# Selective state-space block, then top-two Kronecker-expert feed-forward, in fp32

A Trainium2 kernel in raw Bass, and a series of changes to it. Each change is traced through the code, then its result is given.

The kernel walks eight segments of 512 positions. Every engine runs nine passes through `passes`: pass i does, up to pass 7, the state-space part of segment i and, from pass 1 on, the feed-forward part of segment i-1, interleaved call by call. In the feed-forward part Pool weights the tokens into `xp` and their hidden values into `hs`, PE multiplies them with expert tables at register-held offsets, Scalar copies PSUM into `t1` and `t2`, and DVE adds the results into `xir`. SP moves segments through `x1_scratch` and `x2_scratch`. Semaphores counted up over all passes order the engines and guard the two-slot buffers and the PSUM banks.

## The inputs

The reference program's inputs, by name, type and shape:

~~~text
L0_attn_x: float32 [4, 1024, 128]
L0_attn_in_proj_w: float32 [644, 128]
L0_attn_conv_w: float32 [384, 4]
L0_attn_conv_b: float32 [384]
L0_attn_dt_bias: float32 [4]
L0_attn_lambda_base: float32 [4, 32]
L0_attn_theta_base: float32 [4, 32]
L0_attn_theta_w1: float32 [128, 48]
L0_attn_theta_w2: float32 [48, 128]
L0_attn_viscosity_eta: float32 [4, 32]
L0_attn_D: float32 [4]
L0_attn_norm_w: float32 [256]
L0_attn_out_proj_w: float32 [128, 256]
L0_ffn_W_up: float32 [64, 1024]
L0_ffn_A_up: float32 [64, 64, 32]
L0_ffn_B_up: float32 [64, 64, 32]
L0_ffn_scale_up: float32 [1]
L0_ffn_bias_up: float32 [4096]
L0_ffn_W_down: float32 [64, 4096]
L0_ffn_A_down: float32 [64, 32, 64]
L0_ffn_B_down: float32 [64, 32, 64]
L0_ffn_scale_down: float32 [1]
L0_ffn_bias_down: float32 [1024]
~~~

## The kernel

This version passes the check below. Parts that the changes do not touch are left out, as marked.

~~~python
import math
from contextlib import ExitStack
import numpy as np
import concourse.bass as bass
from concourse import mybir
FP32 = mybir.dt.float32
I32 = mybir.dt.int32
U32 = mybir.dt.uint32
ALU = mybir.AluOpType
ACT = mybir.ActivationFunctionType
AX = mybir.AxisListType
P = 128
BATCH, LENGTH, DM = 4, 1024, 128
DI = 256
HEADS, HD = 4, 64
NK = 32
LORA = 48
TAPS = 4
CHUNK = 64
SEG = 512
NSEG = BATCH * LENGTH // SEG
TILES = SEG // P
NC = SEG // CHUNK
MID = CHUNK // 2 - 1
LIMIT = 30.0
EPS = 1e-5
TWO_PI_HI = 6.28125
TWO_PI_LO = 2 * math.pi - 6.28125
ROUND = 12582912.0
PI_SAFE = 3.1415925
E = 64
D1 = D2 = 32
F1 = F2 = 64
TOK = SEG * DM // (D1 * D2)
RPT = D1 * D2 // DM
GRP = 8
UNIT = GRP // 2
NG = TOK // GRP
NU = TOK // UNIT
NW = 2 * DI + 2 * 2 * NK + HEADS
C_Z, C_X, C_BC, C_DT = 0, DI, 2 * DI, 2 * DI + 4 * NK
def block_kernel(nc, x, w_in, conv_w, conv_b, dt_bias, lam_base, th_base, th_w1, th_w2, eta, d_skip,
# ... lines 43 to 45 left out
    with ctx:
        def sb(name, shape, dt=FP32):
            return ctx.enter_context(nc.sbuf_tensor(name, shape, dt))
        def sem(name):
            return ctx.enter_context(nc.semaphore(name))
# ... lines 51 to 125 left out
        BLK = 3 * NC + 2 * SEG
# ... lines 127 to 162 left out
        bank = [ctx.enter_context(nc.psum_tensor(f"bank{n}", [P, 512], FP32)) for n in range(8)]
# ... lines 164 to 180 left out
        def apart(eng):
            eng.sem_inc(s["passed"], 1)
# ... lines 183 to 198 left out
        PAIRS = ((0, 0), (0, 1), (1, 0), (1, 1))
        def passes(eng, one_pass):
            one_pass(0, True, False)
            with eng.Fori(1, NSEG) as i:
                one_pass(i, True, True)
            one_pass(NSEG, False, True)
        @block.sync
        def _(sp):
# ... lines 207 to 211 left out
            sp.dma_start(xin[:], x[0:SEG, :].rearrange("(c p) d -> p c d", p=P)).then_inc(s["x_in"], 16)
            sp.dma_start(tab[0:D1], a_up).then_inc(s["weights"], 16)
            sp.dma_start(tab[D1:2 * D1], b_up).then_inc(s["weights"], 16)
            sp.dma_start(tab[F1:2 * F1, :, 0:D1], a_down).then_inc(s["weights"], 16)
            sp.dma_start(tab[F1:2 * F1, :, D1:2 * D1], b_down).then_inc(s["weights"], 16)
            sp.dma_start(wdn[0:F1], w_down[:, 0:F2 // 2]).then_inc(s["weights"], 16)
            sp.dma_start(wdn[F1:2 * F1], w_down[:, F2 // 2:]).then_inc(s["weights"], 16)
            general = General(sp, "sp")
            def ssm(i):
                sp.wait_ge(s["xc"], i * 3 + 3)
                for h in range(2):
                    for a, (first, second) in enumerate(((0, 0), (NK, NK), (2 * NK, 3 * NK), (3 * NK, 2 * NK))):
                        for r, src in ((0, first), (NK, second)):
                            to = h * 2 * NK + r
                            sp.dma_start(cbr[to:to + NK, a, :], cv[src:src + NK, 2, :]).then_inc(s["rep_bc"], 16)
# ... lines 227 to 235 left out
                with general.taken():
                    n = general.before()
                    sp.wait_ge(s["gen_src_in"], n + 1)
                    for q in range(2):
                        if q == 1:
                            sp.wait_ge(s["gen_done"], n * 2 + 1)
                        for h in range(2):
                            for r in range(2):
                                src, to = (2 * q + h) * NK, h * 2 * NK + r * NK
                                for a, array in enumerate((gen_src[:, 0], cs, sn, gen_src[:, 1])):
                                    sp.dma_start(gen_st[to:to + NK, a], array[src:src + NK, :])\
                                        .then_inc(s["gen_dma"], 16)
                    general.count()
                here = i * SEG
                sp.wait_ge(s["x1r"], i * TILES + TILES)
                sp.dma_start(x1_scratch[bass.ds(here, SEG), :].rearrange("(c p) d -> p c d", p=P), x1[:])\
                    .then_inc(s["scr"], 16)
                sp.dma_start(xin[:], x[bass.ds(here + SEG, SEG), :].rearrange("(c p) d -> p c d", p=P))\
                    .then_inc(s["x_in"], 16)
                sp.wait_ge(s["xn2"], i * TILES + TILES)
                sp.dma_start(x2_scratch[bass.ds(here, SEG), :].rearrange("(c p) d -> p c d", p=P), xn[:])\
                    .then_inc(s["scr"], 16)
            def result(j):
                sp.wait_ge(s["out_sb"], j * NG + NG)
                sp.dma_start(out[bass.ds(j * SEG, SEG), :].rearrange("(n r) (q j) -> (r q) n j", r=RPT, j=D2),
                             xir[0:D1]).then_inc(s["stored"], 16)
                sp.wait_ge(s["stored"], j * 16 + 16)
            def tokens(i):
                here = i * SEG
                sp.wait_ge(s["scr"], i * 32 + 32)
                sp.dma_start(xir[D1:2 * D1], x2_scratch[bass.ds(here, SEG), :]
                             .rearrange("(n r) (q j) -> (r q) n j", r=RPT, j=D2)).then_inc(s["xi_in"], 16)
                sp.dma_start(xir[0:D1], x1_scratch[bass.ds(here, SEG), :]
                             .rearrange("(n r) (q j) -> (r q) n j", r=RPT, j=D2)).then_inc(s["xr_in"], 16)
            def one_pass(i, ssm_part, ffn_part):
                if ssm_part:
# ... lines 272 to 274 left out
                if ssm_part:
                    tokens(i)
            passes(sp, one_pass)
            sp.wait_ge(s["stored"], 16 * NSEG)
            sp.wait_ge(s["x_in"], 16 * (NSEG + 1))
            sp.wait_ge(s["scr"], 32 * NSEG)
        @block.gpsimd
        def _(pool):
# ... lines 283 to 314 left out
            G = nc.gpsimd
# ... lines 316 to 330 left out
            def second_cos(i):
                pool.wait_ge(s["sincos"], i * 2 + 2)
                pool.wait_ge(s["expd"], i * 4 + 2)
                apart(pool)
                alone(G.tensor_tensor(ec[:, BLK + 2 * SEG:BLK + 3 * SEG], em, cs, ALU.mult), s["sum2"], i + 1)
            def norms(i):
                step = Steps(pool, s["pl"], i, 1)
                pool.wait_ge(s["rmsin"], i + 1)
                alone(G.tensor_tensor(rstd[:], mv[:, :, 0], minus_half[:], ALU.pow), s["rms"], i + 1)
                pool.wait_ge(s["var2"], i + 1)
                apart(pool)
                step(G.tensor_copy(rstd[:], mv[:, :, 1]))
                alone(G.tensor_tensor(rstd[:], rstd[:], minus_half[:], ALU.pow), s["rstd2"], i + 1)
                step.done()
            def weighted(j, groups):
                for g in groups:
# ... lines 347 to 350 left out
                    if g >= 2:
                        pool.wait_ge(s["t1_ps"], j * NU + 2 * (g - 1))
                    n = slice(g * GRP, (g + 1) * GRP)
                    alone(G.tensor_tensor(xp[0:D1, g % 2], xir[D1:2 * D1, n].unsqueeze(2).to_broadcast([D1, GRP, 2, D2]),
                                          pb[D1:2 * D1, 0, n].unsqueeze(3).to_broadcast([D1, GRP, 2, D2]), ALU.mult),
                          s["xp_in"], j * NG + g + 1)
            def weighted_hidden(j, groups):
                for g in groups:
                    if g == 0:
                        pool.wait_ge(s["drows_in"], j * 2 + 2)
                        apart(pool)
                    if g >= 2:
                        pool.wait_ge(s["t2_ps"], j * NG + g - 1)
                    n = slice(g * GRP, (g + 1) * GRP)
                    for half in range(2):
                        f = slice(half * (F2 // 2), (half + 1) * (F2 // 2))
                        rows = slice(half * F1, (half + 1) * F1)
                        alone(G.tensor_tensor(hs[F1:2 * F1, g % 2, :, :, f],
                                              hh[rows, n].unsqueeze(2).to_broadcast([F1, GRP, 2, F2 // 2]),
                                              pb[rows, 1, n].unsqueeze(3).to_broadcast([F1, GRP, 2, F2 // 2]),
                                              ALU.mult), s["hs_in"], j * 2 * NG + 2 * g + half + 1)
            def residual(j):
                pool.wait_ge(s["xr_in"], j * 16 + 16)
                apart(pool)
                alone(G.tensor_tensor(xir[0:D1], xir[0:D1], bias_d[:, :].unsqueeze(1).to_broadcast([D1, TOK, D2]),
                                      ALU.add), s["xrb"], j + 1)
            def one_pass(i, ssm_part, ffn_part):
# ... lines 378 to 380 left out
                if ffn_part:
                    weighted(i - 1, range(0, 5))
                if ssm_part:
                    pool.wait_ge(s["dtheta"], i + 1)
                    alone(G.tensor_tensor(rr[:, :], th[:, :], th[:, :], ALU.mult), s["thsq"], i + 1)
                if ffn_part:
                    weighted(i - 1, range(5, NG))
                if ssm_part:
                    turned_queries(i)
                    second_cos(i)
                if ffn_part:
                    residual(i - 1)
                    weighted_hidden(i - 1, range(NG))
                if ssm_part:
                    norms(i)
            passes(pool, one_pass)
        @block.scalar
        def _(act):
            act.wait_ge(s["consts"], 20)
            act.wait_ge(s["selfs"], 14)
            A = nc.scalar
            def projections(i):
                act.wait_ge(s["xnT_ps"], i + 1)
                A.activation(xnT[:], bank[0][:], ACT.Copy).then_inc(s["xnT"], 1)
                act.wait_ge(s["w1_ps"], i + 1)
                A.activation(lo[0:LORA, :], bank[1][0:LORA, :], ACT.Tanh).then_inc(s["lora"], 1)
                act.wait_ge(s["tails"], i + 1)
                for a, b in enumerate((3, 0, 1)):
                    act.wait_ge(s["xbc_ps"], i * 3 + a + 1)
                    A.activation(xpre[:, a, TAPS - 1:], bank[b][:], ACT.Copy).then_inc(s["xpre_in"], 1)
                for a, b in enumerate((3, 0)):
                    act.wait_ge(s["z_ps"], i * 2 + a + 1)
                    A.activation(zs[:, a, :], bank[b][:], ACT.Silu).then_inc(s["zsilu"], 1)
            def softplus(i):
                act.wait_ge(s["softneg"], i + 1)
                A.activation(dts[:, 2, :], dts[:, 1, :], ACT.Exp).then_inc(s["softexp"], 1)
                act.wait_ge(s["soft1p"], i + 1)
                A.activation(dts[:, 4, :], dts[:, 3, :], ACT.Ln).then_inc(s["softln"], 1)
# ... lines 419 to 431 left out
            def end_keys(i):
                for q in range(2):
                    act.wait_ge(s["bt_ps"], i * 2 + q + 1)
                    for par in range(2):
                        for h in range(2):
                            A.activation(
                                bt[h * CHUNK:(h + 1) * CHUNK, q].rearrange("p (c two) n -> p c two n", two=2)[:, :, par, :],
                                bank[1 + q][par * CHUNK:(par + 1) * CHUNK, :]
                                .rearrange("p (c h n) -> p c h n", c=TILES, h=2)[:, :, h, :],
                                ACT.Copy).then_inc(s["btc"], 1)
            def squares(i):
                for q in range(2):
                    act.wait_ge(s["gated"], i * 2 + q + 1)
                    A.activation(gq[:, q, :], gg[:, q, :], ACT.Square).then_inc(s["gsq"], 1)
            def second_norm(i):
                act.wait_ge(s["x2T_ps"], i + 1)
                A.activation(xnT[:], bank[3][:], ACT.Copy).then_inc(s["x2T"], 1)
            def up_probs(i):
                act.wait_ge(s["diff"], i + 1)
                A.activation(pr[:, 1:2], pr[:, 0:1], ACT.Exp).then_inc(s["pexp"], 1)
            def up(j, units):
                for u in units:
                    act.wait_ge(s["t1_ps"], j * NU + u + 1)
                    if u >= 2:
                        act.wait_ge(s["h_ps"], j * NU + u - 1)
                    A.activation(t1[D1:2 * D1, u % 2].rearrange("p n k f -> p (n k f)"), bank[4 + u % 2][0:D2, :],
                                 ACT.Copy).then_inc(s["t1_in"], 1)
            def gelu(j, groups):
                for g in groups:
                    act.wait_ge(s["hpre_in"], j * NG + g + 1)
                    for half in range(2):
                        f = slice(half * (F2 // 2), (half + 1) * (F2 // 2))
                        A.activation(hh[half * F1:(half + 1) * F1, g * GRP:(g + 1) * GRP], hpre[:, g % 2, :, f],
                                     ACT.Gelu).then_inc(s["h_in"], 1)
            def down_probs(j):
                act.wait_ge(s["ddiff"], j + 1)
                A.activation(pr[:, 1:2], pr[:, 0:1], ACT.Exp).then_inc(s["dpexp"], 1)
            def down(j, groups):
                for g in groups:
                    act.wait_ge(s["t2_ps"], j * NG + g + 1)
                    if g >= 2:
                        act.wait_ge(s["y2_ps"], j * NG + g - 1)
                    A.activation(t2[F1:2 * F1, g % 2].rearrange("p n k f -> p (n k f)"), bank[4 + g % 2][0:F2, :],
                                 ACT.Copy).then_inc(s["t2_in"], 1)
            def one_pass(i, ssm_part, ffn_part):
# ... lines 477 to 501 left out
                    turns(i)
                if ffn_part:
                    gelu(j, (3, 4))
                    up(j, (12, 13))
                    gelu(j, (5,))
                    up(j, (14, 15))
                    gelu(j, (6, 7))
                    down_probs(j)
                    down(j, (0, 1))
                if ssm_part:
                    end_keys(i)
                if ffn_part:
                    down(j, (2, 3, 4))
                if ssm_part:
                    squares(i)
                if ffn_part:
                    down(j, (5, 6))
                if ssm_part:
                    second_norm(i)
                if ffn_part:
                    down(j, (7,))
                if ssm_part:
                    up_probs(i)
            passes(act, one_pass)
        @block.vector
        def _(dve):
            dve.wait_ge(s["weights"], 16 * 24)
            dve.wait_ge(s["consts"], 20)
            dve.wait_ge(s["selfs"], 14)
            V = nc.vector
            for q in range(2):
                V.tensor_scalar(wout[:, q], wout[:, q], nw[:, q:q + 1], None, ALU.mult).then_inc(s["weights"], 1)
            def top2(step, i, layer, logits, ps):
                diff, pexp, probs, row_ps, rows_in = (s[n] for n in (
                    ("diff", "pexp", "probs", "row_ps", "rows_in"),
                    ("ddiff", "dpexp", "dprobs", "drow_ps", "drows_in"))[layer])
                step(V.tensor_copy(lg[:], logits))
                apart(dve)
                step(V.max(top[:], lg[:]))
                apart(dve)
                step(V.max_index(topi[:], top[:], lg[:]))
                step(V.tensor_scalar(pr[:, 6:8], topi[:, 0:2], float(F1), None, ALU.mult))
                V.tensor_tensor(pr[:, 0:1], top[:, 1:2], top[:, 0:1], ALU.subtract).then_inc(diff, 1)
                dve.wait_ge(pexp, i + 1)
                step(V.tensor_scalar(pr[:, 2:3], pr[:, 1:2], 1.0, None, ALU.add))
                step(V.reciprocal(pr[:, 4:5], pr[:, 2:3]))
                V.tensor_tensor(pr[:, 5:6], pr[:, 4:5], pr[:, 1:2], ALU.mult).then_inc(probs, 1)
                dve.wait_ge(row_ps, i + 1)
                V.tensor_copy(offs[:, layer].rearrange("p n k -> p k n"),
                              ps[0:1, 128:128 + 2 * TOK].rearrange("p (k n) -> p k n", k=2)).then_inc(rows_in, 1)
                V.tensor_copy(pb[:, layer].rearrange("p n k -> p k n"),
                              ps[:, 256:256 + 2 * TOK].rearrange("p (k n) -> p k n", k=2)).then_inc(rows_in, 1)
            def reduce_angle(step, ang_, k_):
# ... lines 555 to 558 left out
            def layernorm_stats(step, src, name, i):
                for c in range(TILES):
                    ins = V.bn_stats(stats[:, c], src[:, c])
                    if c < TILES - 1:
                        ins.then_inc(s["dv"], 1)
                        step.n += 1
                    else:
                        step(ins)
                for c in range(TILES):
                    apart(dve)
                    step(V.bn_aggr(mv[:, c], stats[:, c]))
                V.tensor_scalar(mv[:, :, 1], mv[:, :, 1], EPS, None, ALU.add).then_inc(s[name], 1)
            general = General(dve, "dve")
            def first_norm(step, i, first):
                dve.wait_ge(s["x_in"], i * 16 + 16)
                V.tensor_scalar(xpre[:, :, 0:TAPS - 1], xpre[:, :, SEG:], flags[:, bass.ds(i, 1)], None, ALU.mult)\
                    .then_inc(s["tails"], 1)
                layernorm_stats(step, xin, "var1", i)
                dve.wait_ge(s["rstd1"], i + 1)
                if not first:
                    dve.wait_ge(s["scr"], i * 32)
                for c in range(TILES):
                    V.tensor_scalar(xn[:, c], xin[:, c], mv[:, c, 0:1], rstd[:, c:c + 1], ALU.subtract, ALU.mult)\
                        .then_inc(s["xn1"], 1)
            def softplus(step, i):
                dve.wait_ge(s["dt_ps"], i + 1)
                step(V.tensor_tensor(dts[:, 0].rearrange("p (c h) -> p c h", h=HEADS),
                                     bank[2][:, 0:TILES * HEADS].rearrange("p (c h) -> p c h", h=HEADS),
                                     dtb[:, :].unsqueeze(1).to_broadcast([P, TILES, HEADS]), ALU.add))
                V.scalar_tensor_tensor(dts[:, 1], dts[:, 0], -1.0, dts[:, 0], ALU.mult, ALU.min).then_inc(s["softneg"], 1)
                dve.wait_ge(s["softexp"], i + 1)
                V.tensor_scalar(dts[:, 3], dts[:, 2], 1.0, None, ALU.add).then_inc(s["soft1p"], 1)
                dve.wait_ge(s["soft1p"], i + 1)
# ... lines 592 to 604 left out
            def conv(step, i, a):
                dve.wait_ge(s["xpre_in"], i * 3 + a + 1)
                step(V.tensor_scalar(cv[:, a], xpre[:, a, 0:SEG], cw[:, a, 0:1], cb[:, a:a + 1], ALU.mult, ALU.add))
                for k in range(1, TAPS):
                    ins = V.scalar_tensor_tensor(cv[:, a], xpre[:, a, k:k + SEG], cw[:, a, k:k + 1], cv[:, a],
                                                 ALU.mult, ALU.add)
                    if k < TAPS - 1:
                        step(ins)
                    else:
                        ins.then_inc(s["conv"], 1)
# ... lines 615 to 632 left out
            def phases(step, i):
                step(V.tensor_scalar(phi[:, 0:1], phi[:, NC:NC + 1], flags[:, bass.ds(i, 1)], None, ALU.mult))
                angc = ang[:, :].rearrange("p (c n) -> p c n", n=CHUNK)
                step(V.tensor_copy(ksm[:, 0], angc[:, :, CHUNK - 1]))
# ... lines 637 to 661 left out
            def turned(step, i):
                dve.wait_ge(s["sincos"], i * 2 + 2)
                dve.wait_ge(s["expd"], i * 4 + 4)
                for at_, e_, t_ in ((3 * NC, ep, cs), (3 * NC + SEG, ep, sn), (BLK, em, cs), (BLK + SEG, em, sn)):
                    ins = V.tensor_tensor(ec[:, at_:at_ + SEG], e_, t_, ALU.mult)
                    if at_ < BLK + SEG:
                        step(ins)
                    else:
# ... lines 670 to 682 left out
            def general_path(step, i):
                general.read_flag(i)
                with general.taken():
# ... lines 686 to 689 left out
                    for q in range(2):
# ... lines 691 to 700 left out
                        with dve.Fori(0, HD) as p:
                            at_p = n * (2 * HD) + q * HD + p
                            loop = Steps(dve, s["gen_loop"], at_p, 3)
                            V.tensor_copy(sel[:, 0].rearrange("p (h k) -> p h k", h=2),
                                          ident[:].rearrange("p (h w) -> p h w", h=2)[:, :, bass.ds(p, 1)]
                                          .to_broadcast([P, 2, 2 * NK])).then_inc(s["gen_sel"], 1)
                            V.tensor_copy(sel[:, 1], pick[:, bass.ds(p * -1 + HD, P)]).then_inc(s["gen_sel"], 1)
                            dve.wait_ge(s["gen_x_ps"], at_p + 1)
                            loop(V.tensor_tensor(gen_p, bank[1][:], keys, ALU.mult))
# ... lines 710 to 718 left out
            def queries_keys(step, i):
                b_re = cbr[:, 0].rearrange("p (c n) -> p c n", n=CHUNK)[:, :, CHUNK - 1]
                b_im = cbr[:, 1].rearrange("p (c n) -> p c n", n=CHUNK)[:, :, CHUNK - 1]
                step(V.tensor_scalar(bend[:], b_re, im_sign[:, 0:1], None, ALU.mult))
                def chunked(a):
                    return a.rearrange("p (c n) -> p c n", n=CHUNK)
                for q in range(2):
                    cosp, sinp = (st[:, q, 3 * NC + n * SEG:3 * NC + (n + 1) * SEG] for n in range(2))
                    keys_, others = (st[:, q, BLK + n * SEG:BLK + (n + 1) * SEG] for n in range(2))
                    step(V.tensor_tensor(chunked(k2[:, q]), chunked(keys_),
                                         bend[:].unsqueeze(2).to_broadcast([P, NC, CHUNK]), ALU.mult))
                    step(V.tensor_tensor(chunked(tmp[:]), chunked(others),
                                         b_im.unsqueeze(2).to_broadcast([P, NC, CHUNK]), ALU.mult))
                    V.tensor_tensor(k2[:, q], k2[:, q], tmp[:], ALU.add).then_inc(s["k2r"], 1)
                    dve.wait_ge(s["k2r"], i * 2 + q + 1)
                    step(V.tensor_tensor(c1[:, q], cbq[:, 0], cosp, ALU.mult))
                    step(V.tensor_tensor(tmp[:], cbq[:, 1], sinp, ALU.mult))
                    V.tensor_tensor(c1[:, q], c1[:, q], tmp[:], ALU.add).then_inc(s["q1"], 1)
                    dve.wait_ge(s["q1"], i * 2 + q + 1)
                    step(V.scalar_tensor_tensor(c2[:, q], cbr[:, 2], im_sign[:, 0:1], cosp, ALU.mult, ALU.mult))
                    step(V.tensor_tensor(tmp[:], cbr[:, 3], sinp, ALU.mult))
                    V.tensor_tensor(c2[:, q], c2[:, q], tmp[:], ALU.subtract).then_inc(s["q2"], 1)
                    if q == 0:
                        dve.wait_ge(s["q2"], i * 2 + 1)
                for q in range(2):
                    step(V.tensor_scalar(state[:, q], state[:, q], flags[:, bass.ds(i, 1)], None, ALU.mult))
            def chunks(step, i):
                for q in range(2):
                    dve.wait_ge(s["g_ps"], i * 2 + q + 1)
                    V.tensor_tensor(gs[:, q], bank[(3, 0)[q]][:].rearrange("p (c n) -> p c n", n=CHUNK),
                                    causal_ok[:, :].unsqueeze(1).to_broadcast([P, NC, CHUNK]), ALU.mult)\
                        .then_inc(s["gsm"], 1)
                for q in range(2):
                    emid, gend, rho = (st[:, q, n * NC:(n + 1) * NC] for n in range(3))
                    step(V.tensor_tensor(fdec[:, q, 0, 0:NC - 1], gend[:, 0:NC - 1], emid[:, 1:NC], ALU.mult))
                    step(V.tensor_tensor(fdec[:, q, 1, 0:NC - 1], fdec[:, q, 0, 0:NC - 1], rho[:, 1:NC], ALU.mult))
                    step(V.tensor_scalar(ss[:, q, 0], state[:, q], emid[:, 0:1], None, ALU.mult))
                dve.wait_ge(s["u_ps"], i * 2 + 2)
                uq = [bank[1], bank[2]]
                for c in range(NC):
                    for q in range(2):
                        u = uq[q][:, c * HD:(c + 1) * HD]
                        if c == 0:
                            rho0 = st[:, q, 2 * NC:2 * NC + 1]
                            ins = V.scalar_tensor_tensor(vv[:, q, 0], ss[:, q, 0], rho0, u, ALU.mult, ALU.add)
                        else:
                            ins = V.scalar_tensor_tensor(vv[:, q, c], vv[:, q, c - 1], fdec[:, q, 1, c - 1:c], u,
                                                         ALU.mult, ALU.add)
                        step(ins)
                for q in range(2):
                    V.tensor_tensor(ss[:, q, 1:NC], vv[:, q, 0:NC - 1],
                                    fdec[:, q, 0, 0:NC - 1].unsqueeze(2).to_broadcast([P, NC - 1, HD]), ALU.mult)\
                        .then_inc(s["states"], 1)
                    step(V.tensor_scalar(state[:, q], vv[:, q, NC - 1], st[:, q, 2 * NC - 1:2 * NC],
                                         None, ALU.mult))
            def gated(step, i):
                dve.wait_ge(s["zsilu"], i * 2 + 2)
                for q in range(2):
                    dve.wait_ge(s["y_ps"], i * 2 + q + 1)
                    apart(dve)
                    with general.taken():
                        n = general.before()
                        V.tensor_tensor(bank[(3, 0)[q]][:], bank[(3, 0)[q]][:], gen_y[:, q], ALU.add)\
                            .then_inc(s["gen_add"], 1)
                        dve.wait_ge(s["gen_add"], n * 2 + q + 1)
                        apart(dve)
                        if q == 1:
                            general.count()
                    step(V.scalar_tensor_tensor(tmp[:], cv[:, q], dsk[:, q:q + 1], bank[(3, 0)[q]][:], ALU.mult, ALU.add))
                    V.tensor_tensor(gg[:, q], tmp[:], zs[:, q], ALU.mult).then_inc(s["gated"], 1)
                    if q == 0:
                        dve.wait_ge(s["gated"], i * 2 + 1)
            def residual(i):
                dve.wait_ge(s["o_ps"], i + 1)
                V.tensor_scalar(mv[:, :, 0], bank[1][:, 0:TILES], 1.0 / DI, EPS, ALU.mult, ALU.add)\
                    .then_inc(s["rmsin"], 1)
                dve.wait_ge(s["rms"], i + 1)
                for c in range(TILES):
                    V.scalar_tensor_tensor(x1[:, c], bank[2][:, c * DM:(c + 1) * DM], rstd[:, c:c + 1], xin[:, c],
                                           ALU.mult, ALU.add).then_inc(s["x1r"], 1)
            def second_norm(step, i):
                dve.wait_ge(s["x1r"], i * TILES + TILES)
                layernorm_stats(step, x1, "var2", i)
                dve.wait_ge(s["rstd2"], i + 1)
                for c in range(TILES):
                    V.tensor_scalar(xn[:, c], x1[:, c], mv[:, c, 0:1], rstd[:, c:c + 1], ALU.subtract, ALU.mult)\
                        .then_inc(s["xn2"], 1)
            def hidden(j, g):
                dve.wait_ge(s["h_ps"], j * NU + 2 * g + 2)
                if g >= 2:
                    dve.wait_ge(s["h_in"], j * 2 * NG + 2 * (g - 1))
                V.scalar_tensor_tensor(hpre[:, g % 2],
                                       bank[6 + g % 2][0:F1, :].rearrange("p (n f) -> p n f", f=F2),
                                       scale_u[:, 0:1], bias_u[:, :].unsqueeze(1).to_broadcast([F1, GRP, F2]),
                                       ALU.mult, ALU.add).then_inc(s["hpre_in"], 1)
            def down_router(j):
# ... lines 815 to 817 left out
                step.done()
            def results(j, groups):
                for g in groups:
                    if g == 0:
                        dve.wait_ge(s["xrb"], j + 1)
                        apart(dve)
                    dve.wait_ge(s["y2_ps"], j * NG + g + 1)
                    xr = xir[0:D1, g * GRP:(g + 1) * GRP]
                    V.scalar_tensor_tensor(xr, bank[6 + g % 2][0:D1, 0:GRP * D2].rearrange("p (n j) -> p n j", j=D2),
                                           scale_d[:, 0:1], xr, ALU.mult, ALU.add).then_inc(s["out_sb"], 1)
            def one_pass(i, ssm_part, ffn_part):
                j = i - 1
                step = Steps(dve, s["dv"], i, DVE_STEPS)
                if ssm_part:
                    first_norm(step, i, not ffn_part)
                    softplus(step, i)
                    conv(step, i, 0)
                if ffn_part:
                    hidden(j, 0)
                if ssm_part:
                    conv(step, i, 1)
                if ffn_part:
                    hidden(j, 1)
                if ssm_part:
                    conv(step, i, 2)
                    decays(step, i)
                if ffn_part:
# ... lines 845 to 860 left out
                    hidden(j, 6)
                    hidden(j, 7)
                    down_router(j)
                if ssm_part:
                    dve.wait_ge(s["rep_bc"], i * 256 + 256)
                    dve.wait_ge(s["cbq"], i + 1)
                    apart(dve)
                    dve.wait_ge(s["stacked"], i * 128 + 128)
                    apart(dve)
                    general_path(step, i)
                    queries_keys(step, i)
                if ffn_part:
                    results(j, (0,))
                if ssm_part:
                    chunks(step, i)
                if ffn_part:
                    results(j, (1, 2))
                if ssm_part:
                    gated(step, i)
                if ffn_part:
                    results(j, (3, 4))
                if ssm_part:
                    residual(i)
                    second_norm(step, i)
                if ffn_part:
                    results(j, (5, 6, 7))
                if ssm_part:
                    dve.wait_ge(s["lg_ps"], i + 1)
                    top2(step, i, 0, bank[0][0:TOK, 0:E], bank[1])
                    step.done()
            passes(dve, one_pass)
        @block.tensor
        def _(pe):
            T = nc.tensor
            NG = TOK // GRP
            def mm(o, l, r, start=True, stop=True):
                return T.matmul(o, l, r, start=start, stop=stop)
            pe.wait_ge(s["weights"], 16 * 24 + 2)
            pe.wait_ge(s["selfs"], 14)
            general = General(pe, "pe")
            where = [[pe.alloc_register(f"table_{set_}_{n}") for n in range(2 * GRP)] for set_ in range(2)]
            table = tab[:].rearrange("p e f -> p (e f)")
            table_b = tab[:, :, :].rearrange("p e f -> p (e f)")[:, D1:]
            def find(layer, g):
                at_ = g * 2 * GRP
                pe.reg_load(where[g % 2], offs[:, layer].rearrange("p n k -> p (n k)")[:, at_:at_ + 2 * GRP])
            def offset(n, k):
                return pe.snap(where[(n // GRP) % 2][2 * (n % GRP) + k], min_val=0, max_val=(E - 1) * F1)
            def transposes(src, dst):
                for c in range(TILES):
                    ins = T.transpose(dst[:, c * P:(c + 1) * P], src[:, c * P:(c + 1) * P], ident[:])
                return ins
            def rows(ps):
                apart(pe)
                for k in range(2):
                    mm(ps[0:1, 128 + k * TOK:128 + (k + 1) * TOK], pr[:, 6 + k:7 + k], ident[0:TOK, 0:TOK])
                for k in range(2):
                    ins = mm(ps[:, 256 + k * TOK:256 + (k + 1) * TOK],
                             pr[:, 4 + k:5 + k].to_broadcast([TOK, P]), ident[0:TOK, 0:TOK])
                return ins
            def projections(i):
                pe.wait_ge(s["xn1"], i * TILES + TILES)
# ... lines 923 to 931 left out
                mm(bank[1][:], win[:, C_BC:C_BC + P], xnT[:]).then_inc(s["xbc_ps"], 1)
                for a, b in enumerate((3, 0)):
                    pe.wait_ge(s["xpre_in"], i * 3 + a + 1)
                    mm(bank[b][:], win[:, C_Z + a * P:C_Z + (a + 1) * P], xnT[:]).then_inc(s["z_ps"], 1)
# ... lines 936 to 949 left out
            def general_path(i):
                general.read_flag(i)
                with general.taken():
                    n = general.before()
                    for q in range(2):
                        with pe.Fori(0, HD) as p:
                            at_p = n * (2 * HD) + q * HD + p
                            pe.wait_ge(s["gen_sel"], at_p * 2 + 2)
                            mm(bank[1][:], sel[:, 0], cv[:, q]).then_inc(s["gen_x_ps"], 1)
                            pe.wait_ge(s["gen_prod"], at_p + 1)
                            mm(bank[2][:], sel[:, 1], gen_p).then_inc(s["gen_y_ps"], 1)
                    general.count()
# ... lines 962 to 1011 left out
            def second_norm(i):
                pe.wait_ge(s["xn2"], i * TILES + TILES)
                transposes(xn[:].rearrange("p c d -> p (c d)"), bank[3]).then_inc(s["x2T_ps"], 1)
# ... lines 1015 to 1019 left out
                ins.then_inc(s["lg_ps"], 1)
                pe.wait_ge(s["probs"], i + 1)
                rows(bank[1]).then_inc(s["row_ps"], 1)
            def up_second(j, u):
                g = u // 2
                pe.wait_ge(s["t1_in"], j * NU + u + 1)
                if u % 2 == 0 and g >= 2:
                    pe.wait_ge(s["hpre_in"], j * NG + g - 1)
                for n in range(UNIT):
                    col = ((u % 2) * UNIT + n) * F2
                    for k in range(2):
                        ins = mm(bank[6 + g % 2][0:F1, col:col + F2], t1[:, u % 2, n, k],
                                 table[:, bass.ds(offset(u * UNIT + n, k), F2)], k == 0, k == 1)
                ins.then_inc(s["h_ps"], 1)
            def up(j, units):
                for u in units:
                    if u == 0:
                        pe.wait_ge(s["rows_in"], j * 2 + 2)
                        apart(pe)
                    if u % 2 == 0:
                        find(0, u // 2)
                    pe.wait_ge(s["xp_in"], j * NG + u // 2 + 1)
                    if u >= 2:
                        pe.wait_ge(s["t1_in"], j * NU + u - 1)
                    apart(pe)
                    for n in range(UNIT):
                        for k in range(2):
                            col = (2 * n + k) * F1
                            ins = mm(bank[4 + u % 2][0:D2, col:col + F1], xp[:, (u // 2) % 2, (u % 2) * UNIT + n, k],
                                     table[:, bass.ds(offset(u * UNIT + n, k), F1)])
                    ins.then_inc(s["t1_ps"], 1)
                    if u >= 1:
                        up_second(j, u - 1)
                    if u == NU - 1:
                        up_second(j, u)
            def down_router(j):
                pe.wait_ge(s["h_in"], j * 2 * NG + 2 * NG)
                for f in range(F2 // 2):
                    ins = mm(bank[6][0:TOK, 0:E], hh[:, :, f], wdn[:, f], f == 0, f == F2 // 2 - 1)
                ins.then_inc(s["lgd_ps"], 1)
                pe.wait_ge(s["dprobs"], j + 1)
                rows(bank[7]).then_inc(s["drow_ps"], 1)
            def down_second(j, g):
                pe.wait_ge(s["t2_in"], j * NG + g + 1)
                if g >= 2:
                    pe.wait_ge(s["out_sb"], j * NG + g - 1)
                for n in range(GRP):
                    for k in range(2):
                        ins = mm(bank[6 + g % 2][0:D1, n * D2:(n + 1) * D2], t2[:, g % 2, n, k],
                                 table_b[:, bass.ds(offset(g * GRP + n, k), D2)], k == 0, k == 1)
                ins.then_inc(s["y2_ps"], 1)
            def down(j, groups):
                for g in groups:
                    if g == 0:
                        pe.wait_ge(s["drows_in"], j * 2 + 2)
                        apart(pe)
                    find(1, g)
                    pe.wait_ge(s["hs_in"], j * 2 * NG + 2 * g + 2)
                    if g >= 2:
                        pe.wait_ge(s["t2_in"], j * NG + g - 1)
                    apart(pe)
                    for n in range(GRP):
                        for k in range(2):
                            col = (2 * n + k) * D1
                            ins = mm(bank[4 + g % 2][0:F2, col:col + D1], hs[:, g % 2, n, k],
                                     table[:, bass.ds(offset(g * GRP + n, k), D1)])
                    ins.then_inc(s["t2_ps"], 1)
                    if g >= 1:
                        down_second(j, g - 1)
                    if g == NG - 1:
                        down_second(j, g)
            def one_pass(i, ssm_part, ffn_part):
                j = i - 1
                if ssm_part:
                    projections(i)
                if ffn_part:
                    up(j, (0, 1))
                if ssm_part:
# ... lines 1098 to 1115 left out
                if ffn_part:
                    down(j, (0, 1))
                if ssm_part:
                    scores(i)
                if ffn_part:
                    down(j, (2, 3))
                if ssm_part:
                    updates(i)
                if ffn_part:
                    down(j, (4,))
                if ssm_part:
                    outputs(i)
                if ffn_part:
                    down(j, (5,))
                if ssm_part:
                    projected(i)
                if ffn_part:
                    down(j, (6,))
                if ssm_part:
                    second_norm(i)
                if ffn_part:
                    down(j, (7,))
                if ssm_part:
                    up_router(i)
            passes(pe, one_pass)
DVE_STEPS = 115
_ORDER = ["L0_attn_x", "w_in", "conv_w", "conv_b", "dt_bias", "lam_base", "th_base", "th_w1", "th_w2", "eta", "d_skip",
          "norm_w", "w_out", "w_up", "a_up", "b_up", "scale_up", "bias_up", "w_down", "a_down", "b_down",
          "scale_down", "bias_down", "seg_flags"]
def laid_out(i):
# ... lines 1146 to 1152 left out
    def col(a, n=P):
        return np.repeat(a.reshape(1, -1), n, 0)
    first = np.ones(NSEG, np.float32)
    first[::LENGTH // SEG] = 0.0
    return {
        "L0_attn_x": np.concatenate([xf, xf[:SEG]], 0),
        "w_in": wi[rows].T,
# ... lines 1160 to 1172 left out
        "b_up": g["L0_ffn_B_up"].transpose(2, 0, 1),
        "scale_up": col(g["L0_ffn_scale_up"], F1),
        "bias_up": g["L0_ffn_bias_up"].reshape(F1, F2),
        "w_down": g["L0_ffn_W_down"].reshape(E, F1, F2).transpose(1, 2, 0),
        "a_down": g["L0_ffn_A_down"].transpose(2, 0, 1),
        "b_down": g["L0_ffn_B_down"].transpose(2, 0, 1),
        "scale_down": col(g["L0_ffn_scale_down"], D1),
        "bias_down": g["L0_ffn_bias_down"].reshape(D1, D2),
        "seg_flags": col(first),
    }
def kernel(**inputs):
# ... lines 1184 to 1188 left out
    for name in _ORDER:
        a = np.ascontiguousarray(laid[name])
        arrays[f"in_{name}"] = a
        args.append(nc.dram_tensor(f"in_{name}", a.shape, mybir.dt.from_np(a.dtype), kind="ExternalInput").ap())
    args.append(nc.dram_tensor("out_0", (BATCH * LENGTH, DM), FP32, kind="ExternalOutput").ap())
    for name in ("x1_scratch", "x2_scratch"):
        args.append(nc.dram_tensor(name, (BATCH * LENGTH, DM), FP32, kind="Internal").ap())
    block_kernel(nc, *args)
    r = _run(nc, [arrays], core_ids=[0])
    return r.results[0]["out_0"].reshape(BATCH, LENGTH, DM)
~~~

## The check

Each version is built for the chip and then run in the instruction-level simulator with its race detector on. The run must end, and the outputs must be finite and agree with the reference within bounds. A version can fail by a data race (a PSUM bank conflict among them), a semaphore race, a deadlock, NaN or inf, wrong values, a read of memory that it has not written, or a refusal by the build. The simulator fills memory that was never written with NaN and refuses most reads of bytes that still belong to an earlier tile.

## Change 1, to the kernel above

~~~diff
--- before.py
+++ after.py
@@ -390,9 +390,11 @@
                     second_cos(i)
                 if ffn_part:
                     residual(i - 1)
-                    weighted_hidden(i - 1, range(NG))
+                    weighted_hidden(i - 1, range(0, NG - 2))
                 if ssm_part:
                     norms(i)
+                if ffn_part:
+                    weighted_hidden(i - 1, range(NG - 2, NG))
             passes(pool, one_pass)
         @block.scalar
         def _(act):
@@ -901,11 +903,13 @@
             where = [[pe.alloc_register(f"table_{set_}_{n}") for n in range(2 * GRP)] for set_ in range(2)]
             table = tab[:].rearrange("p e f -> p (e f)")
             table_b = tab[:, :, :].rearrange("p e f -> p (e f)")[:, D1:]
-            def find(layer, g):
-                at_ = g * 2 * GRP
-                pe.reg_load(where[g % 2], offs[:, layer].rearrange("p n k -> p (n k)")[:, at_:at_ + 2 * GRP])
-            def offset(n, k):
-                return pe.snap(where[(n // GRP) % 2][2 * (n % GRP) + k], min_val=0, max_val=(E - 1) * F1)
+            def find(layer, u, tokens):
+                regs = where[u % 2][0:2 * tokens]
+                for n, reg in enumerate(regs):
+                    at_ = u * tokens * 2 + n
+                    pe.reg_load(reg, offs[:, layer].rearrange("p n k -> p (n k)")[:, at_:at_ + 1])
+            def offset(u, n):
+                return pe.snap(where[u % 2][n], min_val=0, max_val=(E - 1) * F1)
             def transposes(src, dst):
                 for c in range(TILES):
                     ins = T.transpose(dst[:, c * P:(c + 1) * P], src[:, c * P:(c + 1) * P], ident[:])
@@ -1029,15 +1033,14 @@
                     col = ((u % 2) * UNIT + n) * F2
                     for k in range(2):
                         ins = mm(bank[6 + g % 2][0:F1, col:col + F2], t1[:, u % 2, n, k],
-                                 table[:, bass.ds(offset(u * UNIT + n, k), F2)], k == 0, k == 1)
+                                 table[:, bass.ds(offset(u, 2 * n + k), F2)], k == 0, k == 1)
                 ins.then_inc(s["h_ps"], 1)
             def up(j, units):
                 for u in units:
                     if u == 0:
                         pe.wait_ge(s["rows_in"], j * 2 + 2)
                         apart(pe)
-                    if u % 2 == 0:
-                        find(0, u // 2)
+                    find(0, u, UNIT)
                     pe.wait_ge(s["xp_in"], j * NG + u // 2 + 1)
                     if u >= 2:
                         pe.wait_ge(s["t1_in"], j * NU + u - 1)
@@ -1046,7 +1049,7 @@
                         for k in range(2):
                             col = (2 * n + k) * F1
                             ins = mm(bank[4 + u % 2][0:D2, col:col + F1], xp[:, (u // 2) % 2, (u % 2) * UNIT + n, k],
-                                     table[:, bass.ds(offset(u * UNIT + n, k), F1)])
+                                     table[:, bass.ds(offset(u, 2 * n + k), F1)])
                     ins.then_inc(s["t1_ps"], 1)
                     if u >= 1:
                         up_second(j, u - 1)
@@ -1066,14 +1069,14 @@
                 for n in range(GRP):
                     for k in range(2):
                         ins = mm(bank[6 + g % 2][0:D1, n * D2:(n + 1) * D2], t2[:, g % 2, n, k],
-                                 table_b[:, bass.ds(offset(g * GRP + n, k), D2)], k == 0, k == 1)
+                                 table_b[:, bass.ds(offset(g, 2 * n + k), D2)], k == 0, k == 1)
                 ins.then_inc(s["y2_ps"], 1)
             def down(j, groups):
                 for g in groups:
                     if g == 0:
                         pe.wait_ge(s["drows_in"], j * 2 + 2)
                         apart(pe)
-                    find(1, g)
+                    find(1, g, GRP)
                     pe.wait_ge(s["hs_in"], j * 2 * NG + 2 * g + 2)
                     if g >= 2:
                         pe.wait_ge(s["t2_in"], j * NG + g - 1)
@@ -1082,7 +1085,7 @@
                         for k in range(2):
                             col = (2 * n + k) * D1
                             ins = mm(bank[4 + g % 2][0:F2, col:col + D1], hs[:, g % 2, n, k],
-                                     table[:, bass.ds(offset(g * GRP + n, k), D1)])
+                                     table[:, bass.ds(offset(g, 2 * n + k), D1)])
                     ins.then_inc(s["t2_ps"], 1)
                     if g >= 1:
                         down_second(j, g - 1)
~~~

The change moves `weighted_hidden` groups 6 and 7 behind `norms(i)` on Pool and makes `find` and `offset` load and name table registers per unit, one `reg_load` each. Two things are to be checked: whether `norms(i)` gets `rmsin` and `var2` without needing `hs_in` of groups 6 and 7, and whether each `where` set keeps its offsets until `up_second` or `down_second` has used them.

Pool reaches `norms(i)` after groups 0 to 5, which bring `hs_in` to `j * 16 + 12`. DVE sets `rmsin` in `residual(i)`, behind `results(j, (3, 4))` and `o_ps`. Group 4 awaits `y2_ps` of `j * 8 + 5`, which `down_second(j, 4)` gives inside PE's `down(j, (5,))`, a call that awaits 12. PE calls `scores`, `updates`, `outputs` and `projected` ahead of `down(j, (6,))`, the first to await 14. `var2` needs only `x1r` and DVE's own steps, and `x1r` follows `rms` from the first half of `norms`. So `norms` finishes on twelve, and groups 6 and 7 then need `t2_ps` 5 and 6 of the pass, given by `down` 4 and 5.

`find(0, u, UNIT)` fills eight registers of `where[u % 2]` from entry `u * 8`; `find(1, g, GRP)` fills sixteen from `g * 16`. `offset` snaps entry `2 * n + k` at each use. `up` for unit u loads one set, then `up_second(j, u - 1)` reads the other, which only a later `find` refills. `down` keeps that order with `down_second(j, g - 1)`, and unit 15 and group 7 finish inside their own call. Each set outlives its last use.

Verdict: it passes the check.

Result: the version passed the check.

## Change 2, on top of change 1

~~~diff
--- before.py
+++ after.py
@@ -390,11 +390,9 @@
                     second_cos(i)
                 if ffn_part:
                     residual(i - 1)
-                    weighted_hidden(i - 1, range(0, NG - 2))
+                    weighted_hidden(i - 1, range(NG))
                 if ssm_part:
                     norms(i)
-                if ffn_part:
-                    weighted_hidden(i - 1, range(NG - 2, NG))
             passes(pool, one_pass)
         @block.scalar
         def _(act):
@@ -876,7 +874,7 @@
                 if ssm_part:
                     chunks(step, i)
                 if ffn_part:
-                    results(j, (1, 2))
+                    results(j, (2, 3))
                 if ssm_part:
                     gated(step, i)
                 if ffn_part:
~~~

The change puts all of `weighted_hidden` back ahead of `norms(i)` and makes the `results` call between `chunks` and `gated` take groups 2 and 3 instead of 1 and 2. Two things are to be checked: whether the `results` calls of a pass cover each group exactly once, and whether the `out_sb` count that `down_second` awaits means its `bank[6 + g % 2]` has been read.

The four calls now take groups 0, then 2 and 3, then 3 and 4, then 5, 6 and 7. Group 1 is never added and group 3 is added twice, its second call reading the `xir` slice that its first call wrote. In passes 1 to 7 `gated(step, i)` stands between the two, and its wait on `s["gated"]` holds DVE for a later Vector instruction.

`one_pass(NSEG, False, True)` skips `gated`, so the two group 3 instructions follow each other. Both await the same `y2_ps` of `j * NG + 4`, so the second is not held, and neither awaits `out_sb`. The Trainium skill's VectorE page says that the drain between Vector instructions does not make a same-engine read after write safe. The second read of `xir` is therefore a data race.

`out_sb` still rises eight times a pass. `down_second(j, 3)` awaits `j * 8 + 2`, which groups 0 and 2 supply, so it overwrites `bank[7]` with group 1 unread. That count fails as well, but it shows only as wrong values, compared after the run; the race stops the run first.

Verdict: it fails with a data race.

Result: the version failed with a data race.

~~~text
RaceCondition: Single-core race (core 0)
READ(xir) without proper synchronization with prior op WRITE(xir) which is DVE instruction #1549, but this READ is only synchronized with DVE instructions through #1548.
Prior Instruction I-2588 : DVE TensorScalarPtr wait:S[s_y2_ps]>=60 out=[dt.float32@xir_set+768:[[2048, 32], [1, 256]]] in=[dt.float32@bank7_set:[[512, 32], [1, 256]], dt.float32@scale_d_set:[[1, 32], [1, 1]], dt.float32@xir_set+768:[[2048, 32], [1, 256]]] op0=AluOpType.mult reverse0=False op1=AluOpType.add reverse1=False apply_transpose=False is_tensor_scalar_addr=False is_scalar_tensor_tensor=True is_tensor_tensor_scan=False negate_second_output=False  update:S[s_out_sb]++1
[cut]
~~~

## Change 3, on top of change 1

~~~diff
--- before.py
+++ after.py
@@ -448,7 +448,6 @@
             def second_norm(i):
                 act.wait_ge(s["x2T_ps"], i + 1)
                 A.activation(xnT[:], bank[3][:], ACT.Copy).then_inc(s["x2T"], 1)
-            def up_probs(i):
                 act.wait_ge(s["diff"], i + 1)
                 A.activation(pr[:, 1:2], pr[:, 0:1], ACT.Exp).then_inc(s["pexp"], 1)
             def up(j, units):
@@ -513,17 +512,15 @@
                 if ssm_part:
                     end_keys(i)
                 if ffn_part:
-                    down(j, (2, 3, 4))
+                    down(j, (2, 3, 4, 5))
                 if ssm_part:
                     squares(i)
                 if ffn_part:
-                    down(j, (5, 6))
+                    down(j, (6,))
                 if ssm_part:
                     second_norm(i)
                 if ffn_part:
                     down(j, (7,))
-                if ssm_part:
-                    up_probs(i)
             passes(act, one_pass)
         @block.vector
         def _(dve):
@@ -571,14 +568,12 @@
                     step(V.bn_aggr(mv[:, c], stats[:, c]))
                 V.tensor_scalar(mv[:, :, 1], mv[:, :, 1], EPS, None, ALU.add).then_inc(s[name], 1)
             general = General(dve, "dve")
-            def first_norm(step, i, first):
+            def first_norm(step, i):
                 dve.wait_ge(s["x_in"], i * 16 + 16)
                 V.tensor_scalar(xpre[:, :, 0:TAPS - 1], xpre[:, :, SEG:], flags[:, bass.ds(i, 1)], None, ALU.mult)\
                     .then_inc(s["tails"], 1)
                 layernorm_stats(step, xin, "var1", i)
                 dve.wait_ge(s["rstd1"], i + 1)
-                if not first:
-                    dve.wait_ge(s["scr"], i * 32)
                 for c in range(TILES):
                     V.tensor_scalar(xn[:, c], xin[:, c], mv[:, c, 0:1], rstd[:, c:c + 1], ALU.subtract, ALU.mult)\
                         .then_inc(s["xn1"], 1)
@@ -831,7 +826,7 @@
                 j = i - 1
                 step = Steps(dve, s["dv"], i, DVE_STEPS)
                 if ssm_part:
-                    first_norm(step, i, not ffn_part)
+                    first_norm(step, i)
                     softplus(step, i)
                     conv(step, i, 0)
                 if ffn_part:
@@ -872,20 +867,20 @@
                     general_path(step, i)
                     queries_keys(step, i)
                 if ffn_part:
-                    results(j, (0,))
+                    results(j, (0, 1))
                 if ssm_part:
                     chunks(step, i)
                 if ffn_part:
-                    results(j, (1, 2))
+                    results(j, (2, 3))
                 if ssm_part:
                     gated(step, i)
                 if ffn_part:
-                    results(j, (3, 4))
+                    results(j, (4, 5))
                 if ssm_part:
                     residual(i)
                     second_norm(step, i)
                 if ffn_part:
-                    results(j, (5, 6, 7))
+                    results(j, (6, 7))
                 if ssm_part:
                     dve.wait_ge(s["lg_ps"], i + 1)
                     top2(step, i, 0, bank[0][0:TOK, 0:E], bank[1])
~~~

The change folds `up_probs` into the Scalar `second_norm`, drops the `scr` wait in `first_norm`, and moves `down` and `results` groups earlier. Two things are to be checked: whether the earlier waits on `diff` in `second_norm` and `y2_ps` in `results` can be met without work held up behind them, and whether `xn` is rewritten only after the `x2_scratch` store has read it.

DVE runs `results(j, (4, 5))` ahead of `residual(i)`. Group 5 awaits `down_second(j, 5)` in PE's `down(j, (6,))`, which awaits `hs_in` of `j * 16 + 14`. Pool writes group 6 behind `norms(i)`, which awaits `rmsin` from `residual(i)`: a circle. `diff` closes another: `top2` stands behind group 7, whose `y2_ps` needs `t2_in` from Scalar's `down(j, (7,))`, behind `second_norm`. Pass 0 has no feed-forward part, so both would first block in pass 1, well behind its `first_norm`.

In pass 0 SP stores `x1`, loads `xin`, awaits `xn2`, then stores `xn` to `x2_scratch`; the two stores make up `scr`'s 32. In pass 1 `first_norm` rewrites `xn` after `x_in` and `rstd1`. That `xin` load is issued before SP awaits `xn2`, so its count says nothing of the later store. `lg_ps` and `row_ps`, awaited in pass 0, speak for PE's read of `xn`, and the `scr` wait in `tokens` holds SP only. With `scr` no longer awaited in `first_norm`, the write to `xn` races with the store's read at the head of pass 1, before either circle can form.

Verdict: it fails with a data race.

Result: the version failed with a data race.

~~~text
RaceCondition: Single-core race (core 0)
WRITE(xn) without proper synchronization with prior op READ(xn) that updates s_scr to 32, but this WRITE only waited on s_scr >= 16. The prior op is SDMA packets on HWDGE queue of SP (qSPDynamicHW) engines 0,1,2,3,4,5,6,7,8,9,10,11,12,13,14,15 (#51 on engine 0).
Prior Instruction I-159 :  SP DMACopy wait:S[s_xn2]>=4 out=[dt.float32@x2_scratch_set:[[128, 128], [16384, 4], [1, 128]]] in=[dt.float32@xn_set:[[512, 128], [128, 4], [1, 128]]] queue=qSPDynamicHW mode=Copy oob_is_err=True cce_op=AluOpType.bypass single_packet=False ant_dge_precooked=True  update:S[s_scr]+=16
[cut]
~~~

## Change 4, on top of change 1

~~~diff
--- before.py
+++ after.py
@@ -390,11 +390,9 @@
                     second_cos(i)
                 if ffn_part:
                     residual(i - 1)
-                    weighted_hidden(i - 1, range(0, NG - 2))
+                    weighted_hidden(i - 1, range(NG))
                 if ssm_part:
                     norms(i)
-                if ffn_part:
-                    weighted_hidden(i - 1, range(NG - 2, NG))
             passes(pool, one_pass)
         @block.scalar
         def _(act):
@@ -513,11 +511,11 @@
                 if ssm_part:
                     end_keys(i)
                 if ffn_part:
-                    down(j, (2, 3, 4))
+                    down(j, (2, 3, 4, 5))
                 if ssm_part:
                     squares(i)
                 if ffn_part:
-                    down(j, (5, 6))
+                    down(j, (6,))
                 if ssm_part:
                     second_norm(i)
                 if ffn_part:
~~~

The change puts all of `weighted_hidden` back ahead of `norms(i)` and moves the Scalar engine's `down` group 5 ahead of `squares(i)`. Two things are to be checked: whether `t2_ps` and `y2_ps` reach the counts for `down` group 5 without needing `gsq`, and whether `weighted_hidden` group 7 gets its `t2_ps` count without needing anything that `norms(i)` produces.

Scalar's `down` group 5 awaits `t2_ps` of `j * 8 + 6` and `y2_ps` of `j * 8 + 4`. The first comes from PE's `down(j, (5,))`, which awaits `hs_in` 12 of the pass and `t2_in` 4, the latter from Scalar's group 3. The second comes from `down_second(j, 3)` inside `down(j, (4,))`, on `t2_in` 4 and `out_sb` 2, and DVE delivers groups 0 to 2 ahead of `gated`. `squares` squares `gg`, which exists only after `y_ps`; the mean taken from `bank[1]` is read under `o_ps`. PE calls `projected(i)` behind `down(j, (5,))`. Group 5 therefore passes before `gsq` is wanted, and `squares` follows it.

`weighted_hidden` group 7 awaits `t2_ps` of `j * 8 + 6`, again `down(j, (5,))`. Its twelve `hs_in` counts are groups 0 to 5, earlier on Pool. `norms(i)` gives `rms` and `rstd2`, awaited in DVE's `residual(i)` and `second_norm`, both behind `results(j, (3, 4))`; none of the waits above counts them. The same `t2_ps` shows that PE has read group 5 out of `hs` slot 1, so group 7 may fill it and `norms` comes next.

Verdict: it passes the check.

Result: the version passed the check.

## Change 5, on top of change 1

~~~diff
--- before.py
+++ after.py
@@ -390,11 +390,9 @@
                     second_cos(i)
                 if ffn_part:
                     residual(i - 1)
-                    weighted_hidden(i - 1, range(0, NG - 2))
+                    weighted_hidden(i - 1, range(NG))
                 if ssm_part:
                     norms(i)
-                if ffn_part:
-                    weighted_hidden(i - 1, range(NG - 2, NG))
             passes(pool, one_pass)
         @block.scalar
         def _(act):
@@ -872,20 +870,20 @@
                     general_path(step, i)
                     queries_keys(step, i)
                 if ffn_part:
-                    results(j, (0,))
+                    results(j, (0, 1))
                 if ssm_part:
                     chunks(step, i)
                 if ffn_part:
-                    results(j, (1, 2))
+                    results(j, (2, 3))
                 if ssm_part:
                     gated(step, i)
                 if ffn_part:
-                    results(j, (3, 4))
+                    results(j, (4, 5))
                 if ssm_part:
                     residual(i)
                     second_norm(step, i)
                 if ffn_part:
-                    results(j, (5, 6, 7))
+                    results(j, (6, 7))
                 if ssm_part:
                     dve.wait_ge(s["lg_ps"], i + 1)
                     top2(step, i, 0, bank[0][0:TOK, 0:E], bank[1])
~~~

The change puts all of `weighted_hidden` back ahead of `norms(i)` and moves `results` groups 1, 3 and 5 one call earlier on the Vector engine. Two things are to be checked: whether `y2_ps` reaches group 5's count before `residual(i)` without needing `rmsin` or `x1r`, and whether `y2_ps` reaches group 1's count before `chunks` without needing `gsm` or `states`.

Group 5 awaits `y2_ps` of `j * 8 + 6`, from `down_second(j, 5)` inside PE's `down(j, (6,))`. That call awaits `hs_in` 14 of the pass, and Pool now writes group 6 ahead of `norms(i)`, on `t2_ps` 5. It also awaits `t2_in` 5 and 6: Scalar's group 4, then group 5 behind `squares(i)`, whose two `gated` counts DVE gives before `results(j, (4, 5))`. `out_sb` of `j * 8 + 4` is met by groups 0 to 3. PE calls `projected(i)` ahead of `down(j, (6,))`, but `residual(i)` awaits its `o_ps` before it sets `rmsin`; PE's `second_norm`, which awaits `xn2`, stands behind `down(j, (6,))`. Nothing on this path counts `rmsin` or `x1r`.

Group 1 awaits `y2_ps` of `j * 8 + 2`, from `down_second(j, 1)` inside `down(j, (2, 3))`. It needs `hs_in` 6, `t2_in` 1 and 2, and no `out_sb`; Scalar copies groups 0 and 1 ahead of `end_keys`. Of the later state-space calls only `scores(i)` stands ahead. `gsm` and `states` are made in `chunks` out of `g_ps` and `u_ps`, and `updates` and `outputs` come behind `down(j, (2, 3))`. Group 3, wanted before `gated`, comes from `down(j, (4,))`, ahead of `outputs(i)`.

Verdict: it passes the check.

Result: the version passed the check.
